# A change to a kernel

A Trainium2 kernel in raw Bass. Each change is traced through the code before it is run; then its result is given, and at the end why.

## The inputs

From the reference program:

~~~python
kernel_name = 'mk_recurrent_d2_jaxref_r8_4292d5'
~~~

The reference program's inputs, by name, type and shape:

~~~text
L0_attn_q: float32 [8, 512, 128]
L0_attn_W_query: float32 [16, 128, 8]
L0_attn_W_key: float32 [16, 128, 8]
L0_attn_W_val: float32 [16, 128, 8]
L0_attn_W_out: float32 [16, 8, 128]
L0_ffn_norm_w: float32 [128]
L0_ffn_w_macro: float32 [4, 128]
L0_ffn_w_micro: float32 [4, 2, 128]
L0_ffn_w1: float32 [8, 256, 128]
L0_ffn_w2: float32 [8, 128, 256]
L1_attn_random_phases: float32 [128]
L1_attn_W_mag: float32 [128, 128]
L1_attn_b_mag: float32 [128]
L1_attn_W_q: float32 [128, 128]
L1_attn_b_q: float32 [128]
L1_attn_ln_g: float32 [512]
L1_attn_ln_b: float32 [512]
L1_attn_W1: float32 [256, 512]
L1_attn_b1: float32 [256]
L1_attn_W2: float32 [128, 256]
L1_attn_b2: float32 [128]
L1_ffn_router_w: float32 [8, 128]
L1_ffn_w1: float32 [128, 1024]
L1_ffn_w2: float32 [1024, 128]
~~~

## The kernel

This version passes the check below. Parts that the changes do not touch are left out, as marked.

~~~python
from contextlib import ExitStack
import numpy as np
import concourse.bass as bass
from concourse import mybir
F32 = mybir.dt.float32
F32R = mybir.dt.float32r
BF16 = mybir.dt.bfloat16
ALU = mybir.AluOpType
ACT = mybir.ActivationFunctionType
AX = mybir.AxisListType
P = 128
B, S, D = 8, 512, 128
NT = S // P
H, HD = 16, 8
HJ = H // 2
PIECES = 3
# ... lines 17 to 22 left out
E0, F0 = 8, 256
C0 = E0 * F0 // P
LOOPS = 2
GROUPS = 4
E1 = 8
# ... lines 28 to 37 left out
def columns(widths, name):
    at = 0
# ... lines 40 to 43 left out
def build(nc, x, first, second, w1, w2, v1, v2, rows, out):
    ctx = ExitStack()
    with ctx:
# ... lines 47 to 52 left out
        def f_(name):
            return c_first[:, columns(FIRST, name)]
        def g_(name):
            return c_second[:, columns(SECOND, name)]
        ident, wq, wk, wv, wr = f_("ident"), f_("wq"), f_("wk"), f_("wv"), f_("wr")
# ... lines 58 to 61 left out
        w1_hi, w1_lo = sb("w1_hi", [P, C0 * P], F32R), sb("w1_lo", [P, C0 * P], F32R)
        v1_hi, v1_lo = sb("v1_hi", [P, E1 * P], F32R), sb("v1_lo", [P, E1 * P], F32R)
# ... lines 64 to 79 left out
        zs = sb("zs", [P, NT, D])
# ... lines 81 to 83 left out
        xT = sb("xT", [P, S])
        nT = sb("nT", [P, S])
        x_hi, x_lo = sb("x_hi", [P, S], F32R), sb("x_lo", [P, S], F32R)
# ... lines 87 to 89 left out
        v_aug = sb("v_aug", [P, NT * H, 32])
        hid = sb("hid", [P, C0, S])
# ... lines 92 to 95 left out
        mpt = sb("mpt", [PIECES * HJ, S], BF16)
# ... lines 97 to 99 left out
        on = sb("on", [P, NT, 4, 32])
# ... lines 101 to 104 left out
        lg = sb("lg", [P, NT, 12])
# ... lines 106 to 114 left out
        tg, wgt, turns, phq = (probs[:, 0, n, :] for n in range(4))
        ph_abs, cq, sq, wc = (probs[:, 1, n, :] for n in range(4))
# ... lines 117 to 125 left out
        scr = [nc.dram_tensor(f"scr_{n}", [PIECES, 2, HD * HJ, S], BF16).ap() for n in "qk"]
        scr_m = nc.dram_tensor("scr_m", [2, PIECES * HJ, S], BF16).ap()
        zeros = nc.dram_tensor("zeros", [PIECES, HJ, S], BF16).ap()
        ps_s = psum("ps_s", [P, 4, S])
        ps_u = psum("ps_u", [P, 2, S])
        ps_y = psum("ps_y", [P, S])
# ... lines 132 to 137 stand in the diff
            return ctx.enter_context(nc.semaphore(name))
        first_in, second_in, v_in = sem("first_in"), sem("second_in"), sem("v_in")
        w_in = sem("w_in")
        x_in, stored, zeroed = sem("x_in"), sem("stored"), sem("zeroed")
# ... lines 142 to 154 stand in the diff
            body[name] = sem(name)
# ... lines 156 to 169 stand in the diff
        def _(e):
            def stack(in_body):
# ... lines 172 to 175 left out
                if in_body:
                    e.wait_ge(w.s2_ps, 2 * 4 * NT)
                e.wait_ge(w.scr_out, 32)
                for which in range(2):
                    for half in range(2):
                        dst = k_st if which else q_st[:, half]
                        for pattern in (STACK_K if which else STACK_Q):
                            row, first_part, step, n = pattern
                            src = scr[which][first_part:first_part + 1 + step * (n - 1), half]
                            src = src.rearrange("c (k j) n -> k c (j n)", j=HJ)
                            if n > 1 and step == 0:
                                src = src.to_broadcast([HD, n, HJ * S])
                            at = 64 * half + row
# ... lines 189 to 193 left out
            def shift(r):
                e.wait_ge(w.mpt_ok, r + 1)
                e.dma_start(scr_m[r], mpt[:, :]).then_inc(w.m_out, 16)
                e.wait_ge(w.m_out, 16 * (r + 1))
                src = scr_m[r].rearrange("(p g h a) n -> p g h a n", g=2, h=2, a=2)
                for half in range(2):
# ... lines 200 to 206 stand in the diff
                e.sem_clear(range(numbers[0], numbers[-1] + 1))
                for n in go:
# ... lines 209 to 211 left out
            e.dma_start(hid[:, 0:4, :], w1.rearrange("p (a n) -> p a n", a=4)).then_inc(w_in, 16)
            e.dma_start(c_second[:, :], second).then_inc(second_in, 16)
            e.dma_start(rows_sb[:, :], rows).then_inc(second_in, 16)
            e.dma_start(hid[:, 4:6, :], v1.rearrange("p (a n) -> p a n", a=2)).then_inc(w_in, 16)
            e.wait_ge(set_pool, 1)
            e.dma_start(zeros, q_st[64:64 + PIECES, 0]).then_inc(zeroed, 16)
            e.wait_ge(zeroed, 16)
            stack(False)
            e.dma_start(w2_sb[:, :, :], w2.rearrange("p (c d) -> p c d", c=C0)).then_inc(v_in, 16)
            e.dma_start(v2_sb[:, :, :], v2.rearrange("p (c d) -> p c d", c=E1)).then_inc(v_in, 16)
# ... lines 222 to 242 left out
        def _(e):
            def transposed(src, dst, idt, done):
                for t in range(NT):
                    i = e.transpose(dst(t), src(t), idt)
                i.then_inc(done, 1)
            def next_T(in_body):
                e.wait_ge(w.nz_ok, 1)
                if in_body:
                    e.wait_ge(w.p_ok, 2 * 4 * NT)
                transposed(lambda t: z[:, t, :], lambda t: ps_s[:, 3, t * P:(t + 1) * P], ident, w.nzT_ps)
            def next_q():
                e.wait_ge(w.nT_ok, 1)
                e.matmul(ps_s[:, 0, :], wq, nT[:, :], start=True, stop=True).then_inc(w.qkv_ps, 1)
            def next_k():
# ... lines 257 to 267 stand in the diff
                    i = e.matmul(ps_s[:, t, :], q_st[:, half, j, t * P:(t + 1) * P], k_st[:, j, :],
                                 start=True, stop=True)
                i.then_inc(w.s1_ps, 1)
            def shift_rows(r):
                e.wait_ge(w.mp_ok, r + 1)
# ... lines 273 to 278 stand in the diff
                    i = e.matmul(bank[:, t * P:(t + 1) * P], hid[:, m, t * P:(t + 1) * P], weights[:, m, :],
                                 start=c == 0, stop=c == per - 1)
                if t == NT - 1 or (n < LOOPS and ex == E0 - 1 and t == NT // 2 - 1):
                    i.then_inc(w.y_ps, 1)
            e.wait_ge(first_in, 16)
            next_T(False)
# ... lines 285 to 290 stand in the diff
            for c in range(CTX):
                e.matmul(ps_m[:, 0:G1], hid[:, 8, c * P:(c + 1) * P], w1m[:, c, :], start=c == 0, stop=False)
            e.matmul(ps_m[:, 0:G1], ones[0:1, :], rows_sb[:, 0:G1], start=False, stop=True)
            i = e.matmul(ps_m[:, G1:G1 + D], ones[0:1, :], rows_sb[:, G1:G1 + D], start=True, stop=True)
            i.then_inc(set_act, 1)
            e.wait_ge(v_in, 32)
# ... lines 297 to 352 stand in the diff
                                     start=True, stop=True)
                    i.then_inc(w.s2_ps, 1)
                def values(v):
                    g, kt = v // NT, v % NT
                    e.wait_ge(w.p_ok, 2 * v + 2)
                    if kt == 0:
                        if g >= 2:
                            e.wait_ge(w.o_ok, g - 1)
                        elif g == 1:
                            e.wait_ge(w.z_ok, 2 * NT * LOOPS)
                        else:
                            e.wait_ge(w.mpt_ok, 2)
# ... lines 365 to 368 left out
                    i.then_inc(w.pv_ps, 1)
                def back(g):
                    e.wait_ge(w.o_ok, g + 1)
                    if g:
                        e.wait_ge(w.on_ok, g)
                    else:
                        e.wait_ge(w.z_ok, 2 * NT * LOOPS)
                    transposed(lambda t: o_sb[:, t * P:(t + 1) * P], lambda t: ps_m[:, t * P:(t + 1) * P],
# ... lines 377 to 383 stand in the diff
                        scores(v + 1, 1)
                    values(v)
# ... lines 386 to 390 left out
                e.wait_ge(w.on_ok, 4)
                transposed(lambda t: on[:, t, :, :].rearrange("p g k -> p (g k)"),
                           lambda t: ps_m[:, t * P:(t + 1) * P], ident, w.onT_ps)
                e.wait_ge(w.hT_ok, 1)
                for t in range(NT):
# ... lines 396 to 405 stand in the diff
                                 start=True, stop=True)
# ... lines 407 to 431 stand in the diff
                        e.wait_ge(w.sg_in, 1)
                    if ex >= 2:
                        e.wait_ge(w.yc_ok, (E0 - 2) * LOOPS + ex - 1)
# ... lines 435 to 438 left out
                e.wait_ge(w.r_ok, E1)
                e.wait_ge(w.c01_ok, 2)
                for t in range(NT):
# ... lines 442 to 447 stand in the diff
                    for c in range(2, CTX):
                        e.matmul(ps_s[:, t, 0:G1 + 1], ctxt[:, c, t * P:(t + 1) * P], w1g[:, c, :],
                                 start=False, stop=c == CTX - 1)
                    for c in range(3):
                        i = e.matmul(ps_s[:, t, G1 + 1:G1 + 2], squares[:, c, t * P:(t + 1) * P],
                                     mean_col[:, :], start=c == 0, stop=c == 2)
                i.then_inc(w.g_ps, 1)
# ... lines 455 to 467 stand in the diff
                    for c in range(2):
                        i = e.matmul(ps_u[:, 0, t * P:(t + 1) * P], gT[:, c, t * P:(t + 1) * P], w2m[:, c, :],
# ... lines 470 to 475 stand in the diff
            a = e.activation
            def next_T():
                e.wait_ge(w.nzT_ps, 1)
                e.copy(nT[:, :], ps_s[:, 3, :]).then_inc(w.nT_ok, 1)
            def next_first():
                for which in range(2):
                    e.wait_ge(w.qkv_ps, which + 1)
                    e.copy(parts[:, which, 0, :], ps_s[:, which, :]).then_inc(w.part_ok, 1)
            def next_second():
# ... lines 485 to 490 stand in the diff
                    i = a(dst[:, t, :], y_bank[ex % 2][:, t * P:(t + 1) * P], ACT.Copy, scale=cw[:, t, ex:ex + 1])
                i.then_inc(w.yc_ok, 1)
            next_T()
# ... lines 494 to 499 stand in the diff
            e.copy(b1_all[:, :], ps_m[:, 0:G1])
            e.copy(b2_all[:, :], ps_m[:, G1:G1 + D])
# ... lines 502 to 524 stand in the diff
                    for pair in range(2):
                        e.wait_ge(w.s2_ps, 2 * v + pair + 1)
                        a(probs[:, v % 2, 2 * pair:2 * pair + 2, :], ps_s[:, 2 * pair:2 * pair + 2, :], ACT.Exp,
                          scale=float(HD) ** -0.5).then_inc(w.p_ok, 1)
                next_T()
                e.wait_ge(w.onT_ps, 1)
                e.copy(hT[:, :], ps_m[:, :]).then_inc(w.hT_ok, 1)
# ... lines 532 to 538 stand in the diff
                a(tg, ps_u[:, 0, :], ACT.Tanh, bias=b_mag_half[:, :], scale=0.5).then_inc(w.tg_ok, 1)
                def relu(i):
                    e.wait_ge(w.f_ps, i + 1)
# ... lines 542 to 554 stand in the diff
                    a(squares[:, c, :], mem[:, c, :], ACT.Square).then_inc(w.sq_ok, 1)
                e.wait_ge(w.cw_ok, LOOPS + 1)
                e.wait_ge(w.x1_ok, 1)
                base = (E0 - 2) * LOOPS
                for ex in range(E1 - 1):
                    n = base + ex
                    if ex:
                        e.wait_ge(w.za_ok, base if ex < 3 else n - 2)
                    weighted(LOOPS, ex, part_y[:, n % 2] if ex else gate)
                    if ex == 3:
# ... lines 565 to 573 stand in the diff
        @block.gpsimd
        def _(e):
# ... lines 576 to 580 left out
            def power(dst, src, scale, eps, done):
                link(e.tensor_scalar(dst, src, scale, eps, ALU.mult, ALU.add))
                e.tensor_tensor(dst, dst, minus_half[:, :], ALU.pow).then_inc(done, 1)
# ... lines 584 to 592 left out
            with e.Fori(0, B):
                count[0] = 0
                e.tensor_copy(xin[:, :, :], x_next[:, :, :]).then_inc(w.x_used, 1)
                def accumulate(n, ex, dst, last_in):
                    e.wait_ge(w.yc_ok, n + 1)
                    link_in = e.tensor_tensor(dst[:, :, :], dst[:, :, :], part_y[:, n % 2], ALU.add)
                    link_in.then_inc(w.za_ok, 1)
                for loop in range(LOOPS):
# ... lines 601 to 604 left out
                    for ex in range(E0 - 2):
                        n = (E0 - 2) * loop + ex
                        if ex:
                            e.wait_ge(w.za_ok, n)
                        accumulate(n, ex, z, n)
                e.wait_ge(w.z_ok, 2 * NT * LOOPS)
                e.tensor_copy(gate[:, :, :], z[:, :, :]).then_inc(w.zc_ok, 1)
# ... lines 612 to 632 stand in the diff
                e.tensor_tensor(ws[:, :], mem_r, sq, ALU.mult).then_inc(w.rot_in, 1)
                for i in POOL_SQUARES[2:]:
                    e.wait_ge(w.r_ok, i + 1)
                    e.tensor_tensor(hid[:, i, :], hid[:, i, :], hid[:, i, :], ALU.mult).then_inc(w.b_ok, 1)
                base = (E0 - 2) * LOOPS
                for ex in range(1, E1 - 1):
# ... lines 639 to 642 left out
                    e.wait_ge(w.yc_ok, n + 1)
                    if ex > 1:
                        e.wait_ge(w.za_ok, n - 1)
                    e.tensor_tensor(gate[:, :, :], gate[:, :, :], part_y[:, n % 2], ALU.add).then_inc(w.za_ok, 1)
                meet(e, "pool")
        @block.vector
        def _(e):
            setup = [0]
            def step(ins):
                setup[0] += 1
                ins.then_inc(set_up, 1)
                e.wait_ge(set_up, setup[0])
            tt, ts, stt = e.tensor_tensor, e.tensor_scalar, e.scalar_tensor_tensor
# ... lines 656 to 665 left out
            def norm_stats(src, bn, m, done):
# ... lines 667 to 671 left out
                i.then_inc(done, 1)
            def norm_apply(src, dst, m, r, done):
                for t in range(NT):
                    i = ts(dst[:, t, :], src[:, t, :], m[:, t, 0:1], r[:, t:t + 1], ALU.subtract, ALU.mult)
                i.then_inc(done, 1)
            def sum_squares(done):
# ... lines 678 to 680 left out
                i.then_inc(done, 1)
            def rms_apply(r, done):
                for t in range(NT):
                    i = ts(zs[:, t, :], z[:, t, :], r[:, t:t + 1], None, ALU.mult)
                i.then_inc(done, 1)
            def next_norms():
# ... lines 687 to 690 left out
                norm_apply(x_next, z, mv_n, rstd_n, w.nz_ok)
                e.wait_ge(w.nz_ok, 1)
# ... lines 693 to 698 stand in the diff
                    tt(rest[:, which, :], ps_s[:, which, :], parts[:, which, 0, :], ALU.subtract
                       ).then_inc(w.rest_ok, 1)
            def next_third():
                for which in range(2):
                    e.wait_ge(w.part_ok, which + 3)
                    tt(parts[:, which, 2, :], rest[:, which, :], parts[:, which, 1, :], ALU.subtract
# ... lines 705 to 711 stand in the diff
                i = e.memset(tile[:, :], value)
            step(i)
# ... lines 714 to 720 left out
            e.tensor_copy(ident_b[:, :], ident)
            next_rest()
            next_third()
            stt(ph_abs, ws[:, :], -1.0, ws[:, :], ALU.mult, ALU.max)
# ... lines 725 to 752 stand in the diff
                theirs = p.unsqueeze(2).to_broadcast(sh)
                b4 = beat[:, 0:NT * n * n].rearrange("p (t i j) -> p t i j", t=NT, i=n)
                t4 = tie[:, 0:NT * n * n].rearrange("p (t i j) -> p t i j", t=NT, i=n)
                tt(b4, theirs, mine, ALU.is_gt)
# ... lines 757 to 763 left out
                return v.unsqueeze(2).to_broadcast([P, NT, n])
# ... lines 765 to 772 stand in the diff
                e.tensor_reduce(lm[:, :, 0:1], lg[:, :, 0:4], AX.X, ALU.max)
                link(e.tensor_reduce(lm[:, :, 1:5], pair, AX.X, ALU.max))
                tt(ld[:, :, 0:4], lg[:, :, 0:4], lm[:, :, 0:1].to_broadcast([P, NT, 4]), ALU.subtract)
                tt(ld[:, :, 4:12].rearrange("p t (g e) -> p t g e", e=2), pair,
                   lm[:, :, 1:5].unsqueeze(3).to_broadcast([P, NT, 4, 2]), ALU.subtract).then_inc(w.lt_in, 1)
            def router0_ranks(loop):
                pair = lg[:, :, 4:12].rearrange("p t (g e) -> p t g e", e=2)
                e.wait_ge(w.lg_ok, loop + 1)
                tt(first_wins[:, :, :], pair[:, :, :, 0], pair[:, :, :, 1], ALU.is_ge)
                rank_of(lg[:, :, 0:4], 4, low4.unsqueeze(1).to_broadcast([P, NT, 4, 4]))
            def router0_b(loop):
# ... lines 784 to 801 left out
                tt(cwp[:, :, :, 1], gw[:, :, :], cwp[:, :, :, 0], ALU.subtract).then_inc(w.cw_ok, 1)
            def max_of(n):
                e.wait_ge(w.s1_ps, n + 1)
                t = 2 * (n % 2)
                e.tensor_reduce(smax[:, t:t + 2, n // 2], ps_s[:, t:t + 2, :], AX.X, ALU.max).then_inc(w.max_ok, 1)
            def negated_maxima(r):
                e.wait_ge(w.max_ok, ROUND_UNITS * (r + 1))
                if r:
                    e.wait_ge(w.mpt_ps, r)
                sm = smax[:, :, HJ * r:HJ * (r + 1)]
                link(ts(mp[:, :, 0:HJ], sm, -1.0, None, ALU.mult))
                link(stt(mrest[:, :, :], sm, -1.0, mp[:, :, 0:HJ], ALU.mult, ALU.subtract))
                link(e.tensor_copy(mp[:, :, HJ:2 * HJ], mrest[:, :, :]))
                tt(mp[:, :, 2 * HJ:3 * HJ], mrest[:, :, :], mp[:, :, HJ:2 * HJ], ALU.subtract
                   ).then_inc(w.mp_ok, 1)
# ... lines 817 to 835 stand in the diff
                        for t in range(NT):
                            if ex == E0 - 2 and t == 0:
                                e.wait_ge(w.y_ps, (E0 + 1) * loop + ex + 1)
                            if ex == E0 - 1:
                                e.wait_ge(w.z_ok, 2 * NT * loop + NT)
                                e.wait_ge(w.y_ps, (E0 + 1) * loop + ex + 1 + t // (NT // 2))
                            bank = last_bank(t) if ex == E0 - 1 else y_bank[ex % 2]
                            stt(z[:, t, :], bank[:, t * P:(t + 1) * P], cw[:, t, ex:ex + 1], z[:, t, :],
                                ALU.mult, ALU.add).then_inc(w.z_ok, 1)
# ... lines 845 to 851 stand in the diff
                for g in range(4):
                    e.wait_ge(w.pv_ps, NT * (g + 1))
                    if g:
                        e.wait_ge(w.oN_ps, g)
                    e.tensor_copy(o_sb[:, :], ps_u[:, g % 2, :]).then_inc(w.o_ok, 1)
                    e.wait_ge(w.oN_ps, g + 1)
                    src = ps_m[:, :].rearrange("p (a k) -> p a k", k=32)
                    link(e.reciprocal(oden[:, :, :], src[:, :, HD:HD + 1]))
                    dst = on[:, :, g, :].rearrange("p t (a v) -> p t a v", v=HD)
                    tt(dst, ps_m[:, :].rearrange("p (t a k) -> p t a k", t=NT, k=32)[:, :, :, 0:HD],
                       oden[:, :, 0].rearrange("p (t a) -> p t a", t=NT).unsqueeze(3).to_broadcast([P, NT, 4, HD]),
                       ALU.mult).then_inc(w.on_ok, 1)
                    if g == 0:
                        e.wait_ge(w.zc_ok, 1)
# ... lines 866 to 868 left out
                e.wait_ge(w.att_ps, 1)
                e.wait_ge(w.gate_ok, 1)
                e.wait_ge(w.x_used, 1)
                link(tt(x1f, ps_y[:, :], gf, ALU.mult))
                tt(x1f, x1f, xf, ALU.add).then_inc(w.x1_ok, 1)
                e.wait_ge(w.x1_ok, 1)
                norm_stats(x1, bn6, mv, w.stats_ok)
# ... lines 876 to 884 stand in the diff
                e.tensor_tensor_scan(acc[:, :], tg, ones_row[:, :], 0.0, ALU.add, ALU.add
                                     ).then_inc(w.acc_ok, 1)
                link(stt(wgt, tg, 1.0, xT[:, :], ALU.add, ALU.mult))
                tt(wc, wgt, cos_phi[:, :], ALU.mult)
                link(tt(ws[:, :], wgt, sin_phi[:, :], ALU.mult))
                e.wait_ge(w.mq_ps, 2)
# ... lines 891 to 897 stand in the diff
                    tt(hid[:, i, :], hid[:, i, :], hid[:, i, :], ALU.mult).then_inc(w.a_ok, 1)
                e.tensor_tensor_scan(mem_r, ones_row[:, :], wc, 0.0, ALU.mult, ALU.add)
                link(e.tensor_tensor_scan(mem_i, ones_row[:, :], ws[:, :], 0.0, ALU.mult, ALU.add))
                e.wait_ge(w.inv_in, 1)
# ... lines 902 to 909 stand in the diff
                e.wait_ge(w.sq_ok, 3)
                link(tt(mem_i, mem_i, cq, ALU.mult))
                e.wait_ge(w.rot_in, 2)
                tt(ctxt[:, 2, :], wc, turns, ALU.add).then_inc(w.ri_ok, 1)
                tt(ctxt[:, 3, :], mem_i, ws[:, :], ALU.subtract).then_inc(w.ri_ok, 1)
                e.wait_ge(w.sg_ok, 1)
                link(ts(le[:, :, 0:E1], le[:, :, 0:E1], 1.0, None, ALU.add))
                link(e.reciprocal(lg[:, :, 0:E1], le[:, :, 0:E1]))
                rk = rank_of(lg[:, :, 0:E1], E1, low8.unsqueeze(1).to_broadcast([P, NT, E1, E1]))
                link(stt(cw[:, :, :], rk, 1.5, lg[:, :, 0:E1], ALU.is_lt, ALU.mult))
                link(e.tensor_reduce(wsum[:, :], cw[:, :, :], AX.X, ALU.add))
# ... lines 921 to 926 stand in the diff
                link(e.tensor_copy(stat[:, :, :], ps_s[:, :, G1:G1 + 2]))
                link(tt(var[:, :], stat[:, :, 0], stat[:, :, 0], ALU.mult))
                tt(var[:, :], stat[:, :, 1], var[:, :], ALU.subtract).then_inc(w.var_ok, 1)
                e.wait_ge(w.rstd_ok, 3)
# ... lines 931 to 936 stand in the diff
                e.wait_ge(w.ynb_ok, 1)
                link(tt(of, ps_u[:, 0, :], ynf, ALU.add))
                e.wait_ge(w.y_ps, (E0 + 1) * LOOPS + E1)
                e.wait_ge(w.za_ok, (E0 - 2) * LOOPS + E1 - 2)
                e.wait_ge(w.cw_ok, LOOPS + 1)
# ... lines 942 to 945 left out
                e.wait_ge(w.gate_ok, 2)
                link(tt(of, of, gf, ALU.mult))
                tt(of, of, x1f, ALU.add).then_inc(w.out_ok, 1)
                meet(e, "dve")
_INPUTS = ("x", "first", "second", "w1", "w2", "v1", "v2", "rows")
def _layouts(i):
# ... lines 952 to 954 left out
    first = dict(
        ident=np.eye(P, dtype=np.float32),
        wq=by_half(a["L0_attn_W_query"]),
        wk=by_half(a["L0_attn_W_key"]),
        wv=a["L0_attn_W_val"].transpose(1, 0, 2).reshape(D, D),
        wr=np.concatenate([a["L0_ffn_w_macro"], a["L0_ffn_w_micro"].reshape(E0, D)]).T,
        norm_w=column(a["L0_ffn_norm_w"]),
# ... lines 962 to 1004 left out
~~~

## The check

Each version is built for the chip and then run in the instruction-level simulator with its race detector on. The run must end, and the outputs must be finite and agree with the reference within bounds. A version can fail by a data race, a semaphore race, a deadlock, NaN or inf, wrong values, a read of memory that it has not written, or a refusal by the build. The simulator fills memory that was never written with NaN and refuses most reads of bytes that still belong to an earlier tile. The race detector takes semaphore waits and drains, with what follows from them, as order. Queue order serves between TensorE's matmuls and transposes, except in the row-tile case below; on another engine it does not order a compute instruction's write after an earlier compute instruction's read, whatever the distance. It also counts as data races, when nothing orders them, two engines on one PSUM bank and 32-partition quadrant, reads included; two matmuls from different row tiles of one tiling mode into one bank and quadrant; and two Pool instructions in which different Q7 cores both read or both write the same 16 partitions, the cores being counted from each operand's start partition. A wait on an engine's compute instruction covers its earlier compute instructions. Most reads of SBUF or PSUM bytes last written under another tensor's name are refused, padding included.

## Change 1, to the kernel above

~~~diff
--- before.py
+++ after.py
@@ -132,6 +132,11 @@
         ps_m = psum("ps_m", [P, S])
         ps_u16 = ps_u[:, 0, :].bitcast(BF16)
         y_bank = (ps_y, ps_m)
+        def u_bank(loop, c):
+            if loop == 0 and c < HEAD_CHUNKS:
+                return ps_s[:, c, :]
+            ring = (ps_u[:, 0, :], ps_u[:, 1, :], ps_y[:, :])
+            return ring[c % 3] if c < 12 else ring[c % 2]
         def last_bank(t):
             return ps_m if t < NT // 2 else ps_u[:, 1, :]
         def sem(name):
@@ -142,13 +147,14 @@
         set_up = sem("set_up")
         set_pool, set_pe, set_act = sem("set_pool"), sem("set_pe"), sem("set_act")
         met = sem("met")
+        split_set = sem("weights_split")
         go = {n: sem(f"go_{n}") for n in ("pe", "act", "dve", "pool")}
         body = {}
         for name in (
             "nstats_ok nrstd_ok nz_ok nssq_ok nzs_ok nzT_ps nT_ok qkv_ps part_ok rest_ok parts_ok v_ok "
             "scr_out stack_in x_used ssq_ok rstd_ok zs_ok z_ok zT_ps xT_ok hi_ok lo_ok lg_ps lg_ok lt_in lt_ok "
-            "cw_ok u_ps h_ok y_ps yc_ok za_ok zc_ok s1_ps max_ok mp_ok mpt_ps mpt_ok m_out shift_ok s2_ps p_ok "
-            "pv_ps o_ok oN_ps on_ok onT_ps hT_ok att_ps gate_ok x1_ok stats_ok yn_ok ynb_ok mq_ps r_ok b_ok tg_ok ph_ok "
+            "cw_ok u_ps h_ok y_ps yc_ok za_ok zc_ok s1_ps max_ok mp_ok mpt_ps mpt_ok m_out early_shift late_shift s2_ps p_ok "
+            "pv_ps o_ok oN_ps on_ok onT_ps hT_ok att_ps gate_ok x1_ok stats_ok yn_ok ynb_ok mq_ps r_ok b_ok abs_ok head_T_ps head_xT_ok head_hi_ok head_lo_ok head_lg_ps head_u_ps tg_ok ph_ok "
             "sc_ok acc_ok inv_in mem_ok f_ps a_ok sg_in sg_ok c01_ok rot_in ri_ok sq_ok g_ps var_ok ga_ok "
             "ge_ok gT_ps gT_ok mlp_ps sum_ok out_ok dve pool"
         ).split():
@@ -156,14 +162,16 @@
         numbers = sorted(int(s.num) for s in body.values())
         assert numbers[-1] - numbers[0] == len(numbers) - 1
         w = type("W", (), body)
-        POOL_SQUARES = range(2, 6)
+        shifted = (w.early_shift, w.late_shift)
+        HEAD_CHUNKS = 2
+        POOL_SQUARES = range(0, 6)
         UNITS = 2 * H
         ROUND_UNITS = UNITS // 2
         ORDER = [half * HJ + 2 * g + a for g in range(4) for half in range(2) for a in range(2)]
         after = {}
         for n in range(UNITS):
             r_ = n % ROUND_UNITS
-            at = (n // ROUND_UNITS, (5, 7, 12)[r_] if r_ < 3 else 15 + (r_ - 3) * 5 // 4)
+            at = (n // ROUND_UNITS, (2, 4, 6, 8)[r_] if r_ < 4 else 9 + r_)
             after.setdefault(at, []).append(n)
         block = ctx.enter_context(nc.Block())
         @block.sync
@@ -200,7 +208,7 @@
                     at = 64 * half + ROWS
                     for g in range(2):
                         e.dma_start(q_st[at:at + PIECES, half, 4 * r + 2 * g:4 * r + 2 * g + 2, :], src[:, g, half]
-                                    ).then_inc(w.shift_ok, 16)
+                                    ).then_inc(shifted[r], 16)
             def gather():
                 e.wait_ge(met, 4)
                 e.nop().then_inc(met, -4)
@@ -257,11 +265,15 @@
                 e.matmul(ps_s[:, 1, :], wk, nT[:, :], start=True, stop=True).then_inc(w.qkv_ps, 1)
             def next_v():
                 for t in range(NT):
-                    i = e.matmul(ps_s[:, 2, t * P:(t + 1) * P], nT[:, t * P:(t + 1) * P], wv, start=True, stop=True)
+                    i = e.matmul(ps_u[:, 1, t * P:(t + 1) * P], nT[:, t * P:(t + 1) * P], wv, start=True, stop=True)
                 i.then_inc(w.qkv_ps, 1)
             def unit(n):
                 if n >= 2:
                     e.wait_ge(w.max_ok, n - 1)
+                elif n:
+                    e.wait_ge(w.lg_ok, 1)
+                else:
+                    e.wait_ge(w.h_ok, HEAD_CHUNKS)
                 half, j = ORDER[n // 2] // HJ, ORDER[n // 2] % HJ
                 for a in range(2):
                     t = 2 * (n % 2) + a
@@ -273,6 +285,27 @@
                 e.wait_ge(w.h_ok, C0 * (r + 1))
                 transposed(lambda t: mp[:, t, :], lambda t: ps_u16[0:PIECES * HJ, t * P:(t + 1) * P],
                            ident_b[:, :], w.mpt_ps)
+            def logits(bank, done):
+                for t in range(NT):
+                    i = e.matmul(bank[:, t * 12:(t + 1) * 12], xT[:, t * P:(t + 1) * P], wr, start=True, stop=True)
+                i.then_inc(done, 1)
+            def first_chunk(u, c, low_ready, done):
+                cols = slice(c * P, (c + 1) * P)
+                e.matmul(u, w1_hi[:, cols], x_hi[:, :], start=True, stop=False)
+                e.matmul(u, w1_lo[:, cols], x_hi[:, :], start=False, stop=False)
+                if low_ready is not None:
+                    e.wait_ge(low_ready, 1)
+                e.matmul(u, w1_hi[:, cols], x_lo[:, :], start=False, stop=True).then_inc(done, 1)
+            def head_T():
+                e.wait_ge(w.nzs_ok, 1)
+                transposed(lambda t: zs[:, t, :], lambda t: ps_s[:, 3, t * P:(t + 1) * P], ident, w.head_T_ps)
+            def head_logits():
+                e.wait_ge(w.head_xT_ok, 1)
+                logits(ps_s[:, 2, :], w.head_lg_ps)
+            def head_chunks():
+                e.wait_ge(w.head_hi_ok, 1)
+                for c in range(HEAD_CHUNKS):
+                    first_chunk(u_bank(0, c), c, w.head_lo_ok if c == 0 else None, w.head_u_ps)
             def second_product(bank, n, ex, t, weights, per):
                 for c in range(per):
                     m = per * ex + c
@@ -285,6 +318,10 @@
             next_q()
             next_k()
             next_v()
+            e.wait_ge(split_set, 1)
+            head_T()
+            head_logits()
+            head_chunks()
             e.wait_ge(set_pe, 1)
             for c in range(CTX):
                 i = e.matmul(ps_y[:, 0:G1], ones[:, :], w1g[:, c, 0:G1], start=c == 0, stop=c == CTX - 1)
@@ -297,56 +334,47 @@
             meet(e, "pe")
             with e.Fori(0, B):
                 for loop in range(LOOPS):
-                    for t in range(NT):
-                        if loop:
+                    if loop:
+                        for t in range(NT):
                             e.wait_ge(w.zs_ok, t + 1)
-                        i = e.transpose(ps_m[:, t * P:(t + 1) * P], zs[:, t, :], ident)
-                    i.then_inc(w.zT_ps, 1)
-                    e.wait_ge(w.xT_ok, loop + 1)
-                    for t in range(NT):
-                        i = e.matmul(ps_m[:, t * 12:(t + 1) * 12], xT[:, t * P:(t + 1) * P], wr,
-                                     start=True, stop=True)
-                    i.then_inc(w.lg_ps, 1)
-                    e.wait_ge(w.hi_ok, loop + 1)
-                    for i_ in range(C0):
+                            i = e.transpose(ps_m[:, t * P:(t + 1) * P], zs[:, t, :], ident)
+                        i.then_inc(w.zT_ps, 1)
+                        e.wait_ge(w.xT_ok, 1)
+                        logits(ps_m, w.lg_ps)
+                        e.wait_ge(w.hi_ok, 1)
+                        e.wait_ge(w.mpt_ok, 1)
+                    for i_ in range(0 if loop else HEAD_CHUNKS, C0):
                         n = C0 * loop + i_
-                        if n >= 2:
-                            e.wait_ge(w.h_ok, n - 1)
-                        if loop and i_ == 0:
-                            e.wait_ge(w.mpt_ok, 1)
-                        u, cols = ps_u[:, i_ % 2, :], slice(i_ * P, (i_ + 1) * P)
-                        e.matmul(u, w1_hi[:, cols], x_hi[:, :], start=True, stop=False)
-                        e.matmul(u, w1_lo[:, cols], x_hi[:, :], start=False, stop=False)
-                        if i_ == 0:
-                            e.wait_ge(w.lo_ok, loop + 1)
-                        e.matmul(u, w1_hi[:, cols], x_lo[:, :], start=False, stop=True).then_inc(w.u_ps, 1)
+                        if i_ >= 3:
+                            e.wait_ge(w.h_ok, n - 2 if i_ < 14 else n - 1)
+                        first_chunk(u_bank(loop, i_), i_, w.lo_ok if n == C0 else None, w.u_ps)
                         for m in after.get((loop, i_), ()):
                             unit(m)
                     for ex in range(E0):
                         e.wait_ge(w.h_ok, C0 * loop + 2 * ex + 2)
-                        if ex == 1:
-                            e.wait_ge(w.lg_ok, loop + 1)
+                        if ex == 1 and loop:
+                            e.wait_ge(w.lg_ok, 2)
                         if ex >= 2:
                             e.wait_ge(w.yc_ok, (E0 - 2) * loop + ex - 1)
+                        if ex == E0 - 1:
+                            shift_rows(loop)
                         for t in range(NT):
                             bank = last_bank(t) if ex == E0 - 1 else y_bank[ex % 2]
                             second_product(bank, loop, ex, t, w2_sb, 2)
                             if t % 2:
                                 for m in after.get((loop, C0 + 2 * ex + t // 2), ()):
                                     unit(m)
-                    if loop == 0:
-                        shift_rows(0)
                 def heads(g):
                     return [(0, 2 * g), (0, 2 * g + 1), (1, 2 * g), (1, 2 * g + 1)]
                 def scores(v, pair):
                     g, kt = v // NT, v % NT
                     if v == 0:
                         e.wait_ge(w.max_ok, UNITS - 1 + pair)
-                        e.wait_ge(w.shift_ok, 64)
+                        e.wait_ge(w.early_shift, 64)
                     else:
                         e.wait_ge(w.p_ok, 2 * (v - 1) + pair + 1)
                     if g == 2 and kt == 0:
-                        e.wait_ge(w.shift_ok, 128)
+                        e.wait_ge(w.late_shift, 64)
                     for a in range(2):
                         half, j = heads(g)[2 * pair + a]
                         i = e.matmul(ps_s[:, 2 * pair + a, :], k_st[:, j, kt * P:(kt + 1) * P], q_st[:, half, j, :],
@@ -377,7 +405,6 @@
                                ident, w.oN_ps)
                 scores(0, 0)
                 scores(0, 1)
-                shift_rows(1)
                 for v in range(4 * NT):
                     if v + 1 < 4 * NT:
                         scores(v + 1, 0)
@@ -396,10 +423,9 @@
                     i = e.matmul(ps_y[:, t * P:(t + 1) * P], hT[:, t * P:(t + 1) * P], wo, start=True, stop=True)
                 i.then_inc(w.att_ps, 1)
                 next_k()
-                next_v()
                 e.wait_ge(w.yn_ok, 1)
                 transposed(lambda t: yn[:, t, :], lambda t: ps_m[:, t * P:(t + 1) * P], ident, w.zT_ps)
-                e.wait_ge(w.xT_ok, LOOPS + 1)
+                e.wait_ge(w.xT_ok, LOOPS)
                 e.wait_ge(w.o_ok, 4)
                 for t in range(NT):
                     i = e.matmul(ps_m[:, t * E1:(t + 1) * E1], xT[:, t * P:(t + 1) * P], wr1,
@@ -407,25 +433,23 @@
                 i.then_inc(w.lg_ps, 1)
                 e.matmul(ps_u[:, 0, :], w_mag, xT[:, :], start=True, stop=True).then_inc(w.mq_ps, 1)
                 e.matmul(ps_u[:, 1, :], w_q, xT[:, :], start=True, stop=True).then_inc(w.mq_ps, 1)
-                e.wait_ge(w.hi_ok, LOOPS + 1)
+                e.wait_ge(w.hi_ok, LOOPS)
                 e.wait_ge(w.rest_ok, 2)
                 e.wait_ge(w.part_ok, 2)
                 for i_ in range(E1):
-                    if i_ == 2:
-                        e.wait_ge(w.v_ok, 1)
                     if i_ >= 4:
                         e.wait_ge(w.r_ok, i_ - 3)
                     u, cols = ps_s[:, i_ % 4, :], slice(i_ * P, (i_ + 1) * P)
                     e.matmul(u, v1_hi[:, cols], x_hi[:, :], start=True, stop=False)
                     e.matmul(u, v1_lo[:, cols], x_hi[:, :], start=False, stop=False)
                     if i_ == 0:
-                        e.wait_ge(w.lo_ok, LOOPS + 1)
+                        e.wait_ge(w.lo_ok, LOOPS)
                     e.matmul(u, v1_hi[:, cols], x_lo[:, :], start=False, stop=True).then_inc(w.f_ps, 1)
                 def second_of(ex):
                     if ex in POOL_SQUARES:
-                        e.wait_ge(w.b_ok, ex - POOL_SQUARES[0] + 1)
+                        e.wait_ge(w.b_ok, ex + 1)
                     else:
-                        e.wait_ge(w.a_ok, ex + 1 if ex < POOL_SQUARES[0] else ex + 1 - len(POOL_SQUARES))
+                        e.wait_ge(w.a_ok, ex + 1 - len(POOL_SQUARES))
                     if ex == 0:
                         e.wait_ge(w.x1_ok, 1)
                     if ex == 1:
@@ -442,6 +466,8 @@
                     for c in range(2):
                         e.matmul(ps_s[:, t, 0:G1 + 1], ctxt[:, c, t * P:(t + 1) * P], w1g[:, c, :],
                                  start=c == 0, stop=False)
+                e.wait_ge(w.ph_ok, 1)
+                next_v()
                 e.wait_ge(w.sq_ok, 3)
                 e.wait_ge(w.ri_ok, 2)
                 for t in range(NT):
@@ -455,13 +481,15 @@
                 for ex in range(2, 5):
                     second_of(ex)
                 e.wait_ge(w.tg_ok, 1)
-                e.wait_ge(w.ph_ok, 1)
+                e.wait_ge(w.v_ok, 1)
                 for t in range(NT):
                     e.wait_ge(w.ge_ok, t + 1)
                     for c in range(2):
                         i = e.transpose(ps_u[:, c, t * P:(t + 1) * P], ga[:, t, c * P:(c + 1) * P], ident)
                 i.then_inc(w.gT_ps, 1)
+                head_T()
                 second_of(5)
+                head_logits()
                 second_of(6)
                 e.wait_ge(w.gT_ok, 1)
                 for t in range(NT):
@@ -470,6 +498,7 @@
                                      start=c == 0, stop=c == 1)
                 i.then_inc(w.mlp_ps, 1)
                 second_of(7)
+                head_chunks()
                 meet(e, "pe")
         @block.scalar
         def _(e):
@@ -485,6 +514,9 @@
                 for which in range(2):
                     e.wait_ge(w.rest_ok, which + 1)
                     e.copy(parts[:, which, 1, :], rest[:, which, :]).then_inc(w.part_ok, 1)
+            def head_xT():
+                e.wait_ge(w.head_T_ps, 1)
+                a(xT[:, :], ps_s[:, 3, :], ACT.Copy, scale=f_("norm_w")).then_inc(w.head_xT_ok, 1)
             def weighted(n, ex, dst):
                 e.wait_ge(w.y_ps, (E0 + 1) * n + ex + 1)
                 for t in range(NT):
@@ -494,6 +526,7 @@
             next_first()
             next_second()
             e.wait_ge(set_up, 8)
+            head_xT()
             a(sin_phi[:, :], ws[:, :], ACT.Sin)
             a(cos_phi[:, :], ph_abs, ACT.Sin, bias=half_pi[:, :], scale=-1.0)
             e.wait_ge(set_act, 1)
@@ -502,23 +535,26 @@
             meet(e, "act")
             with e.Fori(0, B):
                 for loop in range(LOOPS):
-                    e.wait_ge(w.zT_ps, loop + 1)
-                    a(xT[:, :], ps_m[:, :], ACT.Copy, scale=f_("norm_w")).then_inc(w.xT_ok, 1)
+                    if loop:
+                        e.wait_ge(w.zT_ps, 1)
+                        a(xT[:, :], ps_m[:, :], ACT.Copy, scale=f_("norm_w")).then_inc(w.xT_ok, 1)
                     for i in range(C0):
                         if i == 4:
                             e.wait_ge(w.lt_in, loop + 1)
                             a(lt[:, :, :], ld[:, :, :], ACT.Tanh, scale=0.5).then_inc(w.lt_ok, 1)
-                        e.wait_ge(w.u_ps, C0 * loop + i + 1)
-                        a(hid[:, i, :], ps_u[:, i % 2, :], ACT.Silu).then_inc(w.h_ok, 1)
+                        if loop or i >= HEAD_CHUNKS:
+                            e.wait_ge(w.u_ps, C0 * loop + i + 1 - HEAD_CHUNKS)
+                        a(hid[:, i, :], u_bank(loop, i), ACT.Silu).then_inc(w.h_ok, 1)
                     e.wait_ge(w.cw_ok, loop + 1)
                     for ex in range(E0 - 2):
                         n = (E0 - 2) * loop + ex
                         if n >= 2:
                             e.wait_ge(w.za_ok, n - 1)
                         weighted(loop, ex, part_y[:, n % 2])
-                    if loop == 0:
-                        e.wait_ge(w.mpt_ps, 1)
-                        e.copy(mpt[:, :], ps_u16[0:PIECES * HJ, 0:S]).then_inc(w.mpt_ok, 1)
+                    e.wait_ge(w.mpt_ps, loop + 1)
+                    if loop:
+                        e.wait_ge(w.m_out, 16)
+                    e.copy(mpt[:, :], ps_u16[0:PIECES * HJ, 0:S]).then_inc(w.mpt_ok, 1)
                 for v in range(4 * NT):
                     if v >= 2:
                         e.wait_ge(w.pv_ps, v - 1)
@@ -532,7 +568,7 @@
                 e.wait_ge(w.zc_ok, 1)
                 a(gate[:, :, :], gate[:, :, :], ACT.Silu).then_inc(w.gate_ok, 1)
                 next_first()
-                e.wait_ge(w.zT_ps, LOOPS + 1)
+                e.wait_ge(w.zT_ps, LOOPS)
                 e.copy(xT[:, :], ps_m[:, :]).then_inc(w.xT_ok, 1)
                 next_second()
                 e.wait_ge(w.mq_ps, 1)
@@ -542,13 +578,13 @@
                     a(hid[:, i, :], ps_s[:, i % 4, :], ACT.Relu).then_inc(w.r_ok, 1)
                 e.wait_ge(w.acc_ok, 1)
                 a(acc[:, :], acc[:, :], ACT.Sqrt, bias=tiny[:, :], scale=MAG).then_inc(w.inv_in, 1)
-                for i in range(6):
+                for i in range(E1):
                     relu(i)
                 e.wait_ge(w.ph_ok, 2)
+                a(ph_abs, phq, ACT.Abs).then_inc(w.abs_ok, 1)
                 a(sq, phq, ACT.Sin).then_inc(w.sc_ok, 1)
+                e.wait_ge(w.abs_ok, 1)
                 a(cq, ph_abs, ACT.Sin, bias=half_pi[:, :], scale=-1.0).then_inc(w.sc_ok, 1)
-                for i in range(6, E1):
-                    relu(i)
                 a(squares[:, 2, :], xT[:, :], ACT.Square).then_inc(w.sq_ok, 1)
                 for c in range(2):
                     e.wait_ge(w.mem_ok, c + 1)
@@ -565,9 +601,11 @@
                         for t in range(NT):
                             e.wait_ge(w.ga_ok, t + 1)
                             a(ga[:, t, :], ga[:, t, :], ACT.Gelu).then_inc(w.ge_ok, 1)
-                    if ex == 5:
+                    if ex == 4:
                         e.wait_ge(w.gT_ps, 1)
                         e.copy(gT[:, :, :], ps_u[:, :, :]).then_inc(w.gT_ok, 1)
+                        e.wait_ge(w.c01_ok, 2)
+                        head_xT()
                 e.wait_ge(w.sum_ok, 1)
                 a(gate[:, :, :], gate[:, :, :], ACT.Silu).then_inc(w.gate_ok, 1)
                 meet(e, "act")
@@ -612,21 +650,21 @@
                 next_norms()
                 e.wait_ge(w.stats_ok, 1)
                 power(rstd[:, :], mv[:, :, 1], 1.0, 1e-5, w.rstd_ok)
-                e.wait_ge(w.xT_ok, LOOPS + 1)
+                e.wait_ge(w.xT_ok, LOOPS)
                 e.tensor_tensor(ctxt[:, 0, :], xT[:, :], cos_phi[:, :], ALU.mult).then_inc(w.c01_ok, 1)
                 e.wait_ge(w.sg_in, 1)
                 e.tensor_tensor(le[:, :, 0:E1], euler[:, :].rearrange("p (t x) -> p t x", t=NT),
                                 ld[:, :, 0:E1], ALU.pow).then_inc(w.sg_ok, 1)
                 e.tensor_tensor(ctxt[:, 1, :], xT[:, :], sin_phi[:, :], ALU.mult).then_inc(w.c01_ok, 1)
+                for i in POOL_SQUARES[:2]:
+                    e.wait_ge(w.r_ok, i + 1)
+                    e.tensor_tensor(hid[:, i, :], hid[:, i, :], hid[:, i, :], ALU.mult).then_inc(w.b_ok, 1)
                 for which in range(2):
                     e.wait_ge(w.part_ok, which + 3)
                     e.tensor_tensor(parts[:, which, 2, :], rest[:, which, :], parts[:, which, 1, :], ALU.subtract
                                     ).then_inc(w.parts_ok, 1)
                 e.tensor_tensor(yn[:, :, :], yn[:, :, :], b2_all[:, :].unsqueeze(1).to_broadcast([P, NT, D]), ALU.add
                                 ).then_inc(w.ynb_ok, 1)
-                for i in POOL_SQUARES[:2]:
-                    e.wait_ge(w.r_ok, i + 1)
-                    e.tensor_tensor(hid[:, i, :], hid[:, i, :], hid[:, i, :], ALU.mult).then_inc(w.b_ok, 1)
                 e.wait_ge(w.mem_ok, 1)
                 e.wait_ge(w.sc_ok, 2)
                 e.tensor_tensor(wc, mem_r, cq, ALU.mult).then_inc(w.rot_in, 1)
@@ -693,6 +731,11 @@
                 sum_squares(w.nssq_ok)
                 e.wait_ge(w.nrstd_ok, 2)
                 rms_apply(rstd_n, w.nzs_ok)
+            def split_x(n, ready, hi_ok, lo_ok):
+                e.wait_ge(ready, n)
+                e.tensor_copy(x_hi[:, :], xT[:, :]).then_inc(hi_ok, 1)
+                e.wait_ge(hi_ok, n)
+                tt(x_lo[:, :], xT[:, :], x_hi[:, :].bitcast(F32), ALU.subtract).then_inc(lo_ok, 1)
             def next_rest():
                 for which in range(2):
                     e.wait_ge(w.part_ok, which + 1)
@@ -705,7 +748,7 @@
                        ).then_inc(w.parts_ok, 1)
             def next_v():
                 e.wait_ge(w.qkv_ps, 3)
-                e.tensor_copy(v_aug[:, :, 0:HD], ps_s[:, 2, :].rearrange("p (a v) -> p a v", v=HD)
+                e.tensor_copy(v_aug[:, :, 0:HD], ps_u[:, 1, :].rearrange("p (a v) -> p a v", v=HD)
                               ).then_inc(w.v_ok, 1)
             for tile, value in ((minus_half, -0.5), (half_pi, float(np.pi / 2)), (tiny, 1e-8),
                                 (euler, float(np.e)), (mean_col, 1.0 / (CTX * P)), (ones, 1.0), (ones_row, 1.0)):
@@ -725,28 +768,24 @@
             step(ts(ws[:, :], ws[:, :], PI_BELOW, -PI_BELOW, ALU.min, ALU.max))
             step(e.memset(v_aug[:, :, HD:HD + 1], 1.0))
             next_v()
+            e.wait_ge(w_in, 32)
+            wv1 = hid[:, 0:4, :].rearrange("p a n -> p (a n)")
+            vv1 = hid[:, 4:6, :].rearrange("p a n -> p (a n)")
+            e.tensor_copy(w1_hi[:, :], wv1)
+            step(e.tensor_copy(v1_hi[:, :], vv1))
+            tt(w1_lo[:, :], wv1, w1_hi[:, :].bitcast(F32), ALU.subtract)
+            tt(v1_lo[:, :], vv1, v1_hi[:, :].bitcast(F32), ALU.subtract).then_inc(split_set, 1)
+            split_x(1, w.head_xT_ok, w.head_hi_ok, w.head_lo_ok)
             e.wait_ge(second_in, 32)
             for c in range(CTX):
                 ts(w1g[:, c, 0:G1], w1m[:, c, :], f_("ln_g")[:, c:c + 1], None, ALU.mult)
                 ts(hid[:, 8, c * P:(c + 1) * P], ones[:, :], f_("ln_b")[:, c:c + 1], None, ALU.mult)
                 e.memset(w1g[:, c, G1:G1 + 1], 1.0 / (CTX * P))
             e.tensor_scalar(b_mag_half[:, :], f_("b_mag"), 0.5, None, ALU.mult).then_inc(set_pe, 1)
-            e.wait_ge(w_in, 32)
-            wv1 = hid[:, 0:4, :].rearrange("p a n -> p (a n)")
-            vv1 = hid[:, 4:6, :].rearrange("p a n -> p (a n)")
-            e.tensor_copy(w1_hi[:, :], wv1)
-            step(e.tensor_copy(v1_hi[:, :], vv1))
-            tt(w1_lo[:, :], wv1, w1_hi[:, :].bitcast(F32), ALU.subtract)
-            step(tt(v1_lo[:, :], vv1, v1_hi[:, :].bitcast(F32), ALU.subtract))
             e.wait_ge(set_act, 1)
             for c in range(CTX):
                 i = stt(w1g[:, c, 0:G1], ps_y[:, 0:G1], -1.0 / (CTX * P), w1g[:, c, 0:G1], ALU.mult, ALU.add)
             meet(e, "dve")
-            def split_x(n):
-                e.wait_ge(w.xT_ok, n)
-                e.tensor_copy(x_hi[:, :], xT[:, :]).then_inc(w.hi_ok, 1)
-                e.wait_ge(w.hi_ok, n)
-                tt(x_lo[:, :], xT[:, :], x_hi[:, :].bitcast(F32), ALU.subtract).then_inc(w.lo_ok, 1)
             def rank_of(p, n, mask):
                 sh = [P, NT, n, n]
                 mine = p.unsqueeze(3).to_broadcast(sh)
@@ -765,8 +804,10 @@
             low4 = lower[:, 0:16].rearrange("p (i j) -> p i j", i=4)
             low8 = lower[:, 64:128].rearrange("p (i j) -> p i j", i=8)
             def router0_a(loop):
-                e.wait_ge(w.lg_ps, loop + 1)
-                e.tensor_copy(lg[:, :, :], ps_m[:, 0:NT * 12].rearrange("p (t x) -> p t x", t=NT)
+                if loop:
+                    e.wait_ge(w.lg_ps, 1)
+                src = ps_m if loop else ps_s[:, 2, :]
+                e.tensor_copy(lg[:, :, :], src[:, 0:NT * 12].rearrange("p (t x) -> p t x", t=NT)
                               ).then_inc(w.lg_ok, 1)
                 e.wait_ge(w.lg_ok, loop + 1)
                 pair = lg[:, :, 4:12].rearrange("p t (g e) -> p t g e", e=2)
@@ -817,19 +858,17 @@
             with e.Fori(0, B):
                 count[0] = 0
                 for loop in range(LOOPS):
-                    split_x(loop + 1)
+                    if loop:
+                        split_x(1, w.xT_ok, w.hi_ok, w.lo_ok)
                     router0_a(loop)
-                    router0_ranks(loop)
                     first_unit = ROUND_UNITS * loop
                     max_of(first_unit)
+                    router0_ranks(loop)
+                    max_of(first_unit + 1)
                     router0_b(loop)
-                    for n in range(first_unit + 1, first_unit + ROUND_UNITS):
+                    for n in range(first_unit + 2, first_unit + ROUND_UNITS):
                         max_of(n)
-                    if loop:
-                        negated_maxima(loop)
-                        e.wait_ge(w.mpt_ps, 2)
-                        e.wait_ge(w.m_out, 16)
-                        e.tensor_copy(mpt[:, :], ps_u16[0:PIECES * HJ, 0:S]).then_inc(w.mpt_ok, 1)
+                    negated_maxima(loop)
                     e.wait_ge(w.za_ok, (E0 - 2) * (loop + 1))
                     e.wait_ge(w.cw_ok, loop + 1)
                     for ex in range(E0 - 2, E0):
@@ -845,7 +884,6 @@
                     e.wait_ge(w.z_ok, 2 * NT * (loop + 1))
                     if loop == 0:
                         sum_squares(w.ssq_ok)
-                        negated_maxima(loop)
                         e.wait_ge(w.rstd_ok, 1)
                         for t in range(NT):
                             ts(zs[:, t, :], z[:, t, :], rstd[:, t:t + 1], None, ALU.mult).then_inc(w.zs_ok, 1)
@@ -876,9 +914,8 @@
                 next_rest()
                 e.wait_ge(w.rstd_ok, 2)
                 norm_apply(x1, yn, mv, rstd, w.yn_ok)
-                next_v()
-                split_x(LOOPS + 1)
-                e.wait_ge(w.lg_ps, LOOPS + 1)
+                split_x(LOOPS, w.xT_ok, w.hi_ok, w.lo_ok)
+                e.wait_ge(w.lg_ps, LOOPS)
                 ts(ld[:, :, 0:E1], ps_m[:, 0:NT * E1].rearrange("p (t x) -> p t x", t=NT), -1.0, None, ALU.mult
                    ).then_inc(w.sg_in, 1)
                 e.wait_ge(w.tg_ok, 1)
@@ -891,7 +928,6 @@
                 stt(phq, ps_u[:, 1, :], f_("b_q"), phi[:, :], ALU.add, ALU.add).then_inc(w.ph_ok, 1)
                 e.wait_ge(w.ph_ok, 1)
                 reduce_turns(link, phq, turns)
-                stt(ph_abs, phq, -1.0, phq, ALU.mult, ALU.max)
                 ts(phq, phq, PI_BELOW, -PI_BELOW, ALU.min, ALU.max).then_inc(w.ph_ok, 1)
                 def squared(i):
                     e.wait_ge(w.r_ok, i + 1)
@@ -902,8 +938,6 @@
                 link(e.reciprocal(inv[:, :], acc[:, :]))
                 stt(mem_r, mem_r, MAG, inv[:, :], ALU.mult, ALU.mult).then_inc(w.mem_ok, 1)
                 stt(mem_i, mem_i, MAG, inv[:, :], ALU.mult, ALU.mult).then_inc(w.mem_ok, 1)
-                squared(0)
-                squared(1)
                 e.wait_ge(w.sc_ok, 2)
                 e.wait_ge(w.mem_ok, 2)
                 tt(turns, mem_i, sq, ALU.mult)
@@ -921,6 +955,7 @@
                 link(ts(wsum[:, :], wsum[:, :], 1e-20, None, ALU.add))
                 link(e.reciprocal(wsum[:, :], wsum[:, :]))
                 tt(cw[:, :, :], cw[:, :, :], bcast(wsum[:, :], E1), ALU.mult).then_inc(w.cw_ok, 1)
+                next_v()
                 squared(6)
                 squared(7)
                 e.wait_ge(w.g_ps, 1)
@@ -931,6 +966,7 @@
                 for t in range(NT):
                     stt(ga[:, t, :], ps_s[:, t, 0:G1], rstd[:, t:t + 1], b1_all[:, :], ALU.mult, ALU.add
                         ).then_inc(w.ga_ok, 1)
+                split_x(1, w.head_xT_ok, w.head_hi_ok, w.head_lo_ok)
                 e.wait_ge(stored, 16)
                 e.nop().then_inc(stored, -16)
                 e.wait_ge(w.mlp_ps, 1)
~~~

### Trace

1. Hunks in order.
 - u_bank: chunk banks are ps_s 0/1 for the head, then a ring of ps_u0, ps_u1, ps_y, then two banks from chunk 12.
 - Semaphores: split_set, early_shift/late_shift (shift_ok gone), abs_ok and head_*.
 - POOL_SQUARES 0..5, HEAD_CHUNKS 2, new `after` table.
 - Sync: shift increments per round.
 - PE: next_v to ps_u1; unit waits; logits, first_chunk, head_T, head_logits, head_chunks; set-up calls; chunk loop; shift_rows at ex 7; next_v moved; head work at the body's end.
 - ACT: head_xT, loop-0 xT dropped, mpt copied in both rounds, all relus first, Abs, gT copy at ex 4.
 - Pool: squares 0 and 1 earlier.
 - DVE: split_x with parameters, weight split moved, router source, maxima order, squares 0/1 and ph_abs dropped, next_v later, head split.

2. Does set-up order the head? PE waits `split_set`, incremented after next_rest and next_v on DVE. So the reads of ps_s 0/1 by DVE are over, and `part_ok` covers ACT's. head_T writes ps_s 3, whose old reader raised nT_ok, which PE waited on. The increment sits on v1_lo, the last of the four weight writes, and covers the others. split_x then needs head_xT_ok, which needs head_T_ps and set_up 8. One `step` was removed, at the very end; the others keep their numbers. The lines that count to 8 are partly left out, but the phase reductions ACT needs come before the moved block. c_first's norm_w reaches ACT behind PE's first_in wait. No cycle shows.

3. Is head work finished when the body reads it? ACT reads ps_s 0 for chunk 0 and DVE reads ps_s 2 without a body wait, and nobody waits on head_u_ps. The body of meet is left out. Set-up ACT ends with `e.copy(b2_all...)`, with no increment, then meet, and the body uses b2_all; DVE's last w1g writes likewise. So meet must already order completed engine work, and the clear in gather follows `wait_ge(met, 4)`.

4. Ring by hand, loop 0. Chunk 2 uses ps_y, free. Chunk 3 uses ps_u0 with h_ok 1; chunk 5 uses ps_y with h_ok 3, exactly chunk 2's Silu. Chunk 12 uses ps_u0, last used by 9, with h_ok 10. Chunk 13 uses ps_u1, last used by 10, with h_ok 11. Chunk 14 waits 13 (reader 12), and 15 waits 14 (reader 13). Product ex 0 takes ps_y, last read by Silu 11, needing h_ok 12; PE already waited 14. ACT waits u_ps 1 at chunk 2 and 14 at chunk 15: fourteen increments, matching.

5. Loop 1. Chunk 0 on ps_u0 waits mpt_ok 1. Chunk 1 on ps_u1 was read by DVE in ex 7, and chunk 2 on ps_y in ex 6; zs_ok 4 follows z_ok 16. `w.lo_ok if n == C0` fires at n=16. u_ps at i=0 is 16+1-2=15, the fifteenth increment. xT_ok, hi_ok, zT_ps and lg_ps start at 1 here and become 2 later, equal to LOOPS.

6. Units. Keys are 2, 4, 6, 8, then 13..24; all lie in 2..31, so sixteen are issued per loop. Unit 0 writes ps_s 0/1 after h_ok 2, when both head Silus have read. Unit 1 writes ps_s 2/3 after lg_ok 1. Unit 2 waits max_ok 1. Could DVE block? It waits lt_ok in router0_b, and ACT supplies that at i=4 from lt_in of router0_a. Unit 3 at chunk 8 needs max_ok 2, produced before router0_b.

7. shift_rows at ex 7 waits mp_ok. DVE issues negated_maxima before its za_ok wait, so there is no cycle. Its bank ps_u0 was last read by chunk 14, covered by h_ok 16; ex 7 uses ps_m and ps_u1. mp's second write waits mpt_ps 1. ACT's second mpt write waits m_out 16, when DMA 0 has read it. values(0) waits mpt_ok 2 before ps_u0.

8. Shift counts: two halves by two g by 16 gives 64 on each new semaphore, so neither round's increments can satisfy the other's wait. Round 0 writes j 0..3, which g 0/1 read; round 1 writes j 4..7, read from g=2 after late_shift. Loop-1 units read j 4..7 while round 0 writes 0..3: disjoint.

9. Removed v_ok at f chunk 2: bank 2 was last read by the exponentials, and next_T waited p_ok 32. next_v now writes ps_u1 after ph_ok 1, the read of that bank. The gT transposes write ps_u0/1 after tg_ok and v_ok. v_aug's old readers are covered by DVE's pv_ps waits. DVE reaches next_v after sq_ok, ri_ok and sg_ok work; PE emits next_v before waiting for sq_ok. No circle.

10. Squares: Pool raises b_ok to 2, then 6; second_of waits ex+1. DVE raises a_ok for 6 and 7; the waits are 1 and 2. Pool waits r_ok before each. DVE lost r_ok 1 and 2, but squared(7) waits r_ok 8.

11. Abs: it reads phq after ph_ok 2, and cq waits abs_ok. Clamping before the absolute value alters it only at the very edge of pi. The Trainium skill's "ScalarE: Activation LUTs" puts abs in every table set as a cheap filler; operands are SBUF.

12. Body-end head. head_T writes ps_s 3 after ge_ok 4, so DVE's ps_s reads are done. Is xT still needed when head_xT overwrites it? Pool's two reads: c01_ok 2. PE's matmuls precede gT_ps. ACT's own Square precedes sq_ok 3, which PE waited on before gT_ps. DVE's split and wgt reads precede ga_ok. x_hi/x_lo are overwritten after r_ok 8, which implies all f matmuls.

13. Deadlock there? ACT at ex 4 needs y_ps of ex 4, then gT_ps and head_T_ps, all ahead of second_of(5). PE's head_logits needs head_xT; second_of(6) needs weighted ex 4, already past. DVE's split waits for head_xT before its mlp_ps wait. PE's mlp needs gT_ok, given earlier. The chain advances.

14. Body names remain contiguous because split_set is allocated before them.

15. No fault was found. The riskiest access is ACT's and DVE's unwaited read of head results across the iteration edge, closed by meet as the b2_all copy requires it; next riskiest is the xT overwrite, closed by `e.wait_ge(w.c01_ok, 2)` and gT_ps. The forecast is a pass.

Verdict before the run: it passes the check (chance of passing: 82 in 100).

### Result

The version passed the check.

## Why change 1 passed

A near version failed with a semaphore race:

~~~text
SemaphoreRace: SP (I-116) increments semaphore 157:shift_ok from 64 to 80 and is not ordered after PE (I-610)'s wait for it >= 64, which can be met by SP (I-109) (incremented it to 16), SP (I-110) (incremented it to 32), SP (I-111) (incremented it to 48), SP (I-112) (incremented it to 64) and also by SP (I-110) (incremented it to 32), SP (I-111) (incremented it to 48), SP (I-112) (incremented it to 64) and this update: on hardware the wait may pass after either.
~~~

From that version to this one:

~~~diff
--- before.py
+++ after.py
@@ -154,5 +154,5 @@
             "nstats_ok nrstd_ok nz_ok nssq_ok nzs_ok nzT_ps nT_ok qkv_ps part_ok rest_ok parts_ok v_ok "
             "scr_out stack_in x_used ssq_ok rstd_ok zs_ok z_ok zT_ps xT_ok hi_ok lo_ok lg_ps lg_ok lt_in lt_ok "
-            "cw_ok u_ps h_ok y_ps yc_ok za_ok zc_ok s1_ps max_ok mp_ok mpt_ps mpt_ok m_out shift_ok s2_ps p_ok "
+            "cw_ok u_ps h_ok y_ps yc_ok za_ok zc_ok s1_ps max_ok mp_ok mpt_ps mpt_ok m_out early_shift late_shift s2_ps p_ok "
             "pv_ps o_ok oN_ps on_ok onT_ps hT_ok att_ps gate_ok x1_ok stats_ok yn_ok ynb_ok mq_ps r_ok b_ok abs_ok head_T_ps head_xT_ok head_hi_ok head_lo_ok head_lg_ps head_u_ps tg_ok ph_ok "
             "sc_ok acc_ok inv_in mem_ok f_ps a_ok sg_in sg_ok c01_ok rot_in ri_ok sq_ok g_ps var_ok ga_ok "
@@ -163,4 +163,5 @@
         assert numbers[-1] - numbers[0] == len(numbers) - 1
         w = type("W", (), body)
+        shifted = (w.early_shift, w.late_shift)
         HEAD_CHUNKS = 2
         POOL_SQUARES = range(0, 6)
@@ -208,5 +209,5 @@
                     for g in range(2):
                         e.dma_start(q_st[at:at + PIECES, half, 4 * r + 2 * g:4 * r + 2 * g + 2, :], src[:, g, half]
-                                    ).then_inc(w.shift_ok, 16)
+                                    ).then_inc(shifted[r], 16)
             def gather():
                 e.wait_ge(met, 4)
@@ -370,9 +371,9 @@
                     if v == 0:
                         e.wait_ge(w.max_ok, UNITS - 1 + pair)
-                        e.wait_ge(w.shift_ok, 64)
+                        e.wait_ge(w.early_shift, 64)
                     else:
                         e.wait_ge(w.p_ok, 2 * (v - 1) + pair + 1)
                     if g == 2 and kt == 0:
-                        e.wait_ge(w.shift_ok, 128)
+                        e.wait_ge(w.late_shift, 64)
                     for a in range(2):
                         half, j = heads(g)[2 * pair + a]
~~~

The easiest place to break was the count behind the first score matmuls. Previously `shift_rows(1)` followed `scores(0, 0)` and `scores(0, 1)` on PE. SP's second round waits for `mpt_ok` 2, which depends on those transposes, so its increments came after PE's `shift_ok` >= 64 wait.

The change calls `shift_rows(loop)` at `ex == E0 - 1`, before any score, so nothing on PE holds round 1 back. With one semaphore, the near version's message shows PE's wait for 64 met either by I-109 to I-112, or by I-110 to I-112 plus I-116. In the second case one round-0 DMA need not have landed. The rule behind the message: an increment that a wait did not count, but that can help meet it, must be ordered after the wait or after the increments that the wait counted. The Trainium skill's DMA page describes the same hazard for DMAs in flight that share one semaphore.

`shifted[r]` separates the rounds. Each issues 2 halves times 2 g, 4 DMAs of 16, exactly 64. `early_shift` >= 64 therefore needs all of round 0, and `late_shift` >= 64 all of round 1 before g == 2. The data is separate too: round 0 writes j 0 to 3, while loop-1 units read j 4 to 7. The mpt overwrite is held by `e.wait_ge(w.m_out, 16)`.

The trace in hindsight. Step 8 decided it: 64 on each semaphore, and neither round can meet the other's wait. It did not spell out that moving `shift_rows(1)` removed the old protection. Step 5 is false in "zs_ok 4 follows z_ok 16": in loop 0 DVE waits for 2 * NT * 1 = 8, from two experts times four tiles; the bank conclusion stands. Step 3 inferred the ordering by meet, whose body is left out, and step 2 rested partly on unprinted set-up steps; the pass settles both for the simulator. A chip is not run.

To carry over. When a producer's call moves ahead of a consumer's exact-count wait, check whether later DMAs on the same semaphore can now help meet that count; if so, one cure is to give each round its own semaphore, another to order the later increments after the wait or after the increments it counts.
